# Hand-synchronised five-engine kernel for a deformable-convolution and top-2 mixture-of-experts block: first full version

A Trainium2 kernel in raw Bass, reviewed for correctness before it was run.

## The reference

~~~python
import numpy as np
import jax
import jax.numpy as jnp
def _softmax(x, axis=-1):
    return jax.nn.softmax(x, axis=axis)
def _gelu(x):
    return jax.nn.gelu(x, approximate=True)
def _silu(x):
    return jax.nn.silu(x)
def _sigmoid(x):
    return jax.nn.sigmoid(x)
def _layernorm(x, axis=-1, eps=1e-05):
    m = jnp.mean(x, axis=axis, keepdims=True)
    v = jnp.var(x, axis=axis, keepdims=True)
    return (x - m) / jnp.sqrt(v + eps)
def _scatter_add(tgt, idx, src, axis=0):
    return tgt.at[idx].add(src)
def _segment_sum(src, seg, n):
    return jax.ops.segment_sum(src, seg, n)
kernel_name = 'mk_metaformer_d1_conv_nchw256_r4_8d0fac'
def setup_inputs(seed: int=0):
    np.random.seed(seed)
    _w = jnp.asarray
    def _rec_inputs():
        import jax
        import jax.numpy as jnp
        _gk = jax.random.key(seed)
        x = -0.0002928 + 1 * jax.random.normal(jax.random.fold_in(_gk, 1), (4, 64, 16, 16), jnp.float32)
        return x
    x = _rec_inputs()
    def _L0_conv_setup():
        import jax, jax.numpy as jnp
        import numpy as np
        K_SIZE = 3
        STRIDE = 1
        DIL = 1
        PAD = (K_SIZE - 1) // 2 * DIL
        OFF_PAD = (K_SIZE - 1) // 2
        KK = K_SIZE * K_SIZE
        def _bilinear_sample(x, ys, xs):
            B, C, H, W = x.shape
            _, K, Ho, Wo = ys.shape
            y0 = jnp.floor(ys)
            x0 = jnp.floor(xs)
            y1, x1 = (y0 + 1.0, x0 + 1.0)
            wy1 = ys - y0
            wy0 = 1.0 - wy1
            wx1 = xs - x0
            wx0 = 1.0 - wx1
            x_flat = x.reshape(B, C, H * W)
            def gather_term(yi, xi, wt):
                valid = (yi >= 0) & (yi < H) & (xi >= 0) & (xi < W)
                yc = jnp.clip(yi, 0, H - 1).astype(jnp.int32)
                xc = jnp.clip(xi, 0, W - 1).astype(jnp.int32)
                idx = (yc * W + xc).reshape(B, -1)
                g = jax.vmap(lambda xf, i: xf[:, i])(x_flat, idx)
                w = (wt * valid.astype(wt.dtype)).reshape(B, 1, -1)
                return g * w
            out = gather_term(y0, x0, wy0 * wx0) + gather_term(y0, x1, wy0 * wx1) + gather_term(y1, x0, wy1 * wx0) + gather_term(y1, x1, wy1 * wx1)
            return out.reshape(B, C, K, Ho, Wo)
        def _dcn_v2(x, w_off, b_off, w_dcn):
            B, C, H, W = x.shape
            om = jax.lax.conv_general_dilated(x, w_off, (STRIDE, STRIDE), [(OFF_PAD, OFF_PAD)] * 2, dimension_numbers=('NCHW', 'OIHW', 'NCHW')) + b_off[None, :, None, None]
            offset = om[:, :2 * KK]
            mask = jax.nn.sigmoid(om[:, 2 * KK:])
            Ho, Wo = (offset.shape[2], offset.shape[3])
            off = offset.reshape(B, KK, 2, Ho, Wo)
            off_y, off_x = (off[:, :, 0], off[:, :, 1])
            kh = (jnp.arange(KK) // K_SIZE).astype(jnp.float32)
            kw = (jnp.arange(KK) % K_SIZE).astype(jnp.float32)
            py = (jnp.arange(Ho) * STRIDE - PAD).astype(jnp.float32)
            px = (jnp.arange(Wo) * STRIDE - PAD).astype(jnp.float32)
            ys = py[None, None, :, None] + (kh * DIL)[None, :, None, None] + off_y
            xs = px[None, None, None, :] + (kw * DIL)[None, :, None, None] + off_x
            sampled = _bilinear_sample(x, ys, xs)
            sampled = sampled * mask[:, None]
            w = w_dcn.reshape(w_dcn.shape[0], C, KK)
            return jnp.einsum('bckhw,ock->bohw', sampled, w)
        key = jax.random.key(seed)
        k1, k2, k3, k4 = jax.random.split(key, 4)
        B, C, H, W = (4, 64, 16, 16)
        O = 64
        x = jax.random.normal(k1, (B, C, H, W), jnp.float32)
        w_off = jax.random.normal(k2, (3 * KK, C, K_SIZE, K_SIZE), jnp.float32) * 0.01
        b_off = jax.random.normal(k3, (3 * KK,), jnp.float32) * 0.01
        w_dcn = jax.random.normal(k4, (O, C, K_SIZE, K_SIZE), jnp.float32) * (1.0 / np.sqrt(C * KK))
        return {'x': x, 'w_off': w_off, 'b_off': b_off, 'w_dcn': w_dcn}
    _L0_conv_all = _L0_conv_setup()
    _L0_conv_in = {k: v for k, v in _L0_conv_all.items() if k in ('w_off', 'b_off', 'w_dcn')}
    del _L0_conv_all
    def _L0_ffn_setup():
        import jax, jax.numpy as jnp
        import numpy as np
        TOP_K = 2
        key = jax.random.key(seed)
        ks = jax.random.split(key, 4)
        B, L, D, H, E = (8, 1024, 64, 256, 8)
        s = 0.02
        return {'x': jax.random.normal(ks[0], (B, L, D), jnp.float32), 'Wg': jax.random.normal(ks[1], (D, E), jnp.float32) * s, 'bg': jnp.zeros((E,), jnp.float32), 'W1': jax.random.normal(ks[2], (E, D, H), jnp.float32) * s, 'b1': jnp.zeros((E, H), jnp.float32), 'W2': jax.random.normal(ks[3], (E, H, D), jnp.float32) * s, 'b2': jnp.zeros((E, D), jnp.float32)}
    _L0_ffn_all = _L0_ffn_setup()
    _L0_ffn_in = {k: v for k, v in _L0_ffn_all.items() if k in ('Wg', 'bg', 'W1', 'b1', 'W2', 'b2')}
    del _L0_ffn_all
    return {'x': x, 'L0_conv_w_off': _L0_conv_in['w_off'], 'L0_conv_b_off': _L0_conv_in['b_off'], 'L0_conv_w_dcn': _L0_conv_in['w_dcn'], 'L0_ffn_Wg': _L0_ffn_in['Wg'], 'L0_ffn_bg': _L0_ffn_in['bg'], 'L0_ffn_W1': _L0_ffn_in['W1'], 'L0_ffn_b1': _L0_ffn_in['b1'], 'L0_ffn_W2': _L0_ffn_in['W2'], 'L0_ffn_b2': _L0_ffn_in['b2']}
def reference(x, L0_conv_w_off, L0_conv_b_off, L0_conv_w_dcn, L0_ffn_Wg, L0_ffn_bg, L0_ffn_W1, L0_ffn_b1, L0_ffn_W2, L0_ffn_b2):
    import jax
    import jax.numpy as jnp
    def _L0_conv_ref(x, w_off, b_off, w_dcn):
        import jax, jax.numpy as jnp
        import numpy as np
        K_SIZE = 3
        STRIDE = 1
        DIL = 1
        PAD = (K_SIZE - 1) // 2 * DIL
        OFF_PAD = (K_SIZE - 1) // 2
        KK = K_SIZE * K_SIZE
        def _bilinear_sample(x, ys, xs):
            B, C, H, W = x.shape
            _, K, Ho, Wo = ys.shape
            y0 = jnp.floor(ys)
            x0 = jnp.floor(xs)
            y1, x1 = (y0 + 1.0, x0 + 1.0)
            wy1 = ys - y0
            wy0 = 1.0 - wy1
            wx1 = xs - x0
            wx0 = 1.0 - wx1
            x_flat = x.reshape(B, C, H * W)
            def gather_term(yi, xi, wt):
                valid = (yi >= 0) & (yi < H) & (xi >= 0) & (xi < W)
                yc = jnp.clip(yi, 0, H - 1).astype(jnp.int32)
                xc = jnp.clip(xi, 0, W - 1).astype(jnp.int32)
                idx = (yc * W + xc).reshape(B, -1)
                g = jax.vmap(lambda xf, i: xf[:, i])(x_flat, idx)
                w = (wt * valid.astype(wt.dtype)).reshape(B, 1, -1)
                return g * w
            out = gather_term(y0, x0, wy0 * wx0) + gather_term(y0, x1, wy0 * wx1) + gather_term(y1, x0, wy1 * wx0) + gather_term(y1, x1, wy1 * wx1)
            return out.reshape(B, C, K, Ho, Wo)
        def _dcn_v2(x, w_off, b_off, w_dcn):
            B, C, H, W = x.shape
            om = jax.lax.conv_general_dilated(x, w_off, (STRIDE, STRIDE), [(OFF_PAD, OFF_PAD)] * 2, dimension_numbers=('NCHW', 'OIHW', 'NCHW')) + b_off[None, :, None, None]
            offset = om[:, :2 * KK]
            mask = jax.nn.sigmoid(om[:, 2 * KK:])
            Ho, Wo = (offset.shape[2], offset.shape[3])
            off = offset.reshape(B, KK, 2, Ho, Wo)
            off_y, off_x = (off[:, :, 0], off[:, :, 1])
            kh = (jnp.arange(KK) // K_SIZE).astype(jnp.float32)
            kw = (jnp.arange(KK) % K_SIZE).astype(jnp.float32)
            py = (jnp.arange(Ho) * STRIDE - PAD).astype(jnp.float32)
            px = (jnp.arange(Wo) * STRIDE - PAD).astype(jnp.float32)
            ys = py[None, None, :, None] + (kh * DIL)[None, :, None, None] + off_y
            xs = px[None, None, None, :] + (kw * DIL)[None, :, None, None] + off_x
            sampled = _bilinear_sample(x, ys, xs)
            sampled = sampled * mask[:, None]
            w = w_dcn.reshape(w_dcn.shape[0], C, KK)
            return jnp.einsum('bckhw,ock->bohw', sampled, w)
        return _dcn_v2(x, w_off, b_off, w_dcn)
    def _L0_ffn_ref(x, Wg, bg, W1, b1, W2, b2):
        import jax, jax.numpy as jnp
        import numpy as np
        TOP_K = 2
        B, L, D = x.shape
        E = W1.shape[0]
        xf = x.reshape(-1, D)
        gate_logits = xf @ Wg + bg
        top_w, top_i = jax.lax.top_k(gate_logits, TOP_K)
        top_w = jax.nn.softmax(top_w, axis=-1)
        w_dense = jnp.sum(jax.nn.one_hot(top_i, E, dtype=xf.dtype) * top_w[..., None], axis=1)
        out = jnp.zeros_like(xf)
        for e in range(E):
            h = jax.nn.gelu(xf @ W1[e] + b1[e], approximate=False)
            out = out + w_dense[:, e:e + 1] * (h @ W2[e] + b2[e])
        return out.reshape(B, L, D)
    def _gn(v, G=32, eps=1e-05):
        B_, C_, H_, W_ = v.shape
        g = v.reshape(B_, G, C_ // G, H_, W_)
        m = jnp.mean(g, axis=(2, 3, 4), keepdims=True)
        s = jnp.var(g, axis=(2, 3, 4), keepdims=True)
        return ((g - m) / jnp.sqrt(s + eps)).reshape(v.shape)
    def _ln_c(v, eps=1e-06):
        m = jnp.mean(v, axis=1, keepdims=True)
        s = jnp.var(v, axis=1, keepdims=True)
        return (v - m) / jnp.sqrt(s + eps)
    def _ln_t(v, eps=1e-05):
        m = jnp.mean(v, axis=-1, keepdims=True)
        s = jnp.var(v, axis=-1, keepdims=True)
        return (v - m) / jnp.sqrt(s + eps)
    def _to_tokens(v):
        B_, C_, H_, W_ = v.shape
        return v.reshape(B_, C_, H_ * W_).transpose(0, 2, 1)
    def _from_tokens(t, like):
        B_, C_, H_, W_ = like.shape
        return t.transpose(0, 2, 1).reshape(B_, C_, H_, W_)
    x = x + _L0_conv_ref(_ln_c(x), L0_conv_w_off, L0_conv_b_off, L0_conv_w_dcn)
    t = _to_tokens(x)
    t = t + _L0_ffn_ref(_ln_t(t), L0_ffn_Wg, L0_ffn_bg, L0_ffn_W1, L0_ffn_b1, L0_ffn_W2, L0_ffn_b2)
    x = _from_tokens(t, x)
    return x
_drawn_inputs = setup_inputs
def setup_inputs(seed=0):
    import zlib
    import numpy as np
    out = dict(_drawn_inputs(seed))
    spreads = {'L0_ffn_bg': (0.0, 0.1), 'L0_ffn_b1': (0.0, 0.711), 'L0_ffn_b2': (0.0, 0.1)}
    factors = {'L0_conv_b_off': 8.0, 'L0_ffn_W1': 3.224, 'L0_ffn_W2': 2.67}
    for name, (base, spread) in spreads.items():
        noise = np.random.default_rng([zlib.crc32(name.encode()), seed]).standard_normal(out[name].shape)
        drawn = base * np.exp(spread * noise) if base else spread * noise
        out[name] = jnp.asarray(drawn.astype(out[name].dtype))
    for name, factor in factors.items():
        out[name] = (out[name] * factor).astype(out[name].dtype)
    return out
~~~

## The kernel

A first version; none has passed the check yet.

The kernel computes the whole block in one launch: channel norm, 3x3 deformable convolution as hat-weight matrices times a value matrix, residual, token norm, and a top-2 mixture of eight experts. Matmul operands are split into float32r high and low parts so that fast matmuls keep close to fp32 accuracy. A 46-slot software pipeline lets the sampling of one image overlap the offsets of the next and the expert work of earlier ones. Semaphores order every hand-over, with PSUM bank reuse tracked by `take` and `released` on the tensor engine.

~~~python
from contextlib import ExitStack
import concourse.bass as bass
from concourse import mybir
F32 = mybir.dt.float32
F32R = mybir.dt.float32r
I32 = mybir.dt.int32
U32 = mybir.dt.uint32
ACT = mybir.ActivationFunctionType
ALU = mybir.AluOpType
P = 128
NB, C, H, W = 4, 64, 16, 16
HW = H * W
NT = HW // P
KS = 3
TAPS = KS * KS
OM = 3 * TAPS
O = 64
E, HID = 8, 256
HC = HID // P
PAIRS = E // 2
ST = HW // P
RPT = P // W
HP, WP = H + 2, W + 2
GROUP = 3
UNITS = TAPS // GROUP
SLOTS = NB * TAPS
STEPS = E * HC
CHAIN = 4
TAIL = 9
V_PIECES = [(st, lo, n) for st in range(ST) for lo, n in ((0, 5), (5, 4))]
LN_C_EPS, LN_T_EPS = 1e-6, 1e-5
AT_RING, A_RING, H_RING, TMP_RING = 3, 3, 3, 4
def tasks(slot):
    b, k = divmod(slot, TAPS)
    found = []
    n, after = b + 1, b - 1
    if n < NB:
        found += {0: [("conv", n)], 1: [("offsets", n)], 2: [("mask", n)]}.get(k, [])
        if 3 <= k < 3 + len(V_PIECES):
            found.append(("value", n, k - 3))
    if 0 <= after < NB:
        found += {0: [("residual", after)], 1: [("stats", after)], 2: [("norm", after)],
                  3: [("stack", after)], 4: [("gate", after)], 5: [("top", after)],
                  6: [("weights", after)], 7: [("spread", after, 0)],
                  8: [("spread", after, 1)]}.get(k, [])
    return found
def ffn_steps(slot):
    b, k = divmod(slot - TAPS - CHAIN, TAPS)
    if b < 0 or b >= NB:
        return []
    if b == NB - 1:
        ends = [0, 2, 4, 5, 8, STEPS]
        return [(b, i) for i in range(ends[k], ends[k + 1])] if k < len(ends) - 1 else []
    return [(b, i) for i in range(STEPS * k // TAPS, STEPS * (k + 1) // TAPS)]
LAST_SLOT = NB * TAPS + TAPS
def metaformer_kernel(nc, x_tok, x_ch, w_off, b_off, w_dcn, wg, bg, w1, b1, w2, b2, out):
    ctx = ExitStack()
    with ctx:
        def sb(name, shape, dt=F32):
            return ctx.enter_context(nc.sbuf_tensor(name, shape, dt))
        def ps(name):
            return ctx.enter_context(nc.psum_tensor(name, [P, 512], F32))
        def sem(name):
            return ctx.enter_context(nc.semaphore(name))
        xt = sb("xt", [P, NB * NT, C])
        xc = sb("xc", [C, NB, HW])
        woff_raw = sb("woff_raw", [P, TAPS, OM])
        wdcn_raw = sb("wdcn_raw", [P, TAPS, O])
        w1_raw = sb("w1_raw", [P, E, HID])
        wg_raw = sb("wg_raw", [P, E])
        boff_bc = sb("boff_bc", [P, OM])
        bg_bc = sb("bg_bc", [P, E])
        b1_col = sb("b1_col", [P, STEPS])
        b2_col = sb("b2_col", [P, PAIRS])
        w2_sb = sb("w2_sb", [P, E, HC, O])
        woff = sb("woff", [P, TAPS, 2 * OM], F32R)
        wdcn_hi = sb("wdcn_hi", [P, TAPS, O], F32R)
        wdcn_lo = sb("wdcn_lo", [P, TAPS, O], F32R)
        w1_hi = sb("w1_hi", [P, E, HID], F32R)
        w1_lo = sb("w1_lo", [P, E, HID], F32R)
        wg_hl = sb("wg_hl", [P, 2 * E], F32R)
        ident = sb("ident", [P, P])
        fold = sb("fold", [P, O])
        sel_f = sb("sel_f", [2 * E, PAIRS, 2, O])
        sel = sb("sel", [2 * E, PAIRS, 2 * O], F32R)
        grid = sb("grid", [P, W])
        eight = sb("eight", [P, E])
        power = sb("power", [P, NB * NT])
        pidx = sb("pidx", [P, 1], I32)
        prow_i = sb("prow_i", [P, 1], I32)
        pcol_i = sb("pcol_i", [P, 1], I32)
        prow = sb("prow", [P, 1])
        pcol = sb("pcol", [P, 1])
        tapyx = sb("tapyx", [P, 2 * TAPS])
        base = sb("base", [P, NT, OM])
        st1 = sb("st1", [P, NB * NT, 6])
        mv1 = sb("mv1", [P, NB * NT, 2])
        ve1 = sb("ve1", [P, NB * NT])
        rs1 = sb("rs1", [P, NB * NT])
        xn1 = sb("xn1", [P, NB * NT, C])
        xn1_hl = sb("xn1_hl", [P, NB * NT, 2 * C], F32R)
        xpad = sb("xpad", [P, NB, HP, WP], F32R)
        xflat = sb("xflat", [P, NB, HW], F32R)
        om_sb = sb("om_sb", [2 * OM, 2, HW])
        pos_a = sb("pos_a", [P, NT, OM])
        pos = sb("pos", [P, 2, NT, OM])
        tanh_m = sb("tanh_m", [P, 2, NT, TAPS])
        mask = sb("mask", [P, 2, NT, TAPS])
        dist = sb("dist", [P, NT, 2 * TAPS, W])
        adist = sb("adist", [P, NT, 2 * TAPS, W])
        hats = sb("hats", [P, 2, NT, 2 * TAPS, W])
        haty = sb("haty", [P, 2, NT, TAPS, W])
        at = sb("at", [P, AT_RING, NT, GROUP, HW])
        a_hi = sb("a_hi", [P, A_RING, ST, HW], F32R)
        a_lo = sb("a_lo", [P, A_RING, ST, HW], F32R)
        v_hl = sb("v_hl", [P, NB, ST, TAPS, 2 * O], F32R)
        c1 = sb("c1", [O, 2, HW])
        c2 = sb("c2", [O, 2, HW])
        t1 = sb("t1", [O, NB, HW])
        st2 = sb("st2", [P, NT, 6])
        mv2 = sb("mv2", [P, 2, NT, 2])
        ve2 = sb("ve2", [P, 2, NT])
        rs2 = sb("rs2", [P, 2, NT])
        xn2 = sb("xn2", [P, NT, C])
        xn2_hl = sb("xn2_hl", [P, NT, 2 * C], F32R)
        x2s = sb("x2s", [P, 2, HW], F32R)
        lg_sb = sb("lg_sb", [2 * E, HW])
        lg_a = sb("lg_a", [P, NT, E])
        logit = sb("logit", [P, NT, E])
        top = sb("top", [P, NT, 8])
        topi = sb("topi", [P, NT, 8], U32)
        topf = sb("topf", [P, NT, 2])
        diff = sb("diff", [P, NT])
        tanh_d = sb("tanh_d", [P, NT])
        pw = sb("pw", [P, NT, 2])
        onehot = sb("onehot", [P, NT, 2, E])
        gated = sb("gated", [P, NT, 2, E])
        wd = sb("wd", [P, NT, E])
        wd_hl = sb("wd_hl", [P, NT, 2 * E], F32R)
        wt = sb("wt", [2 * E, HW], F32R)
        spread = sb("spread", [P, 2, PAIRS, HW])
        hid = sb("hid", [P, H_RING, HW])
        tmp = sb("tmp", [P, TMP_RING, HW])
        ya = sb("ya", [P, 3, HW])
        fin = sb("fin", [O, NB, HW])
        bank_t = [ps("bank_t0"), ps("bank_t1")]
        bank_o = ps("bank_o")
        bank_p = ps("bank_p")
        bank_c = ps("bank_c")
        bank_h = [ps("bank_h0"), ps("bank_h1")]
        bank_y = ps("bank_y")
        V0_BANKS = [bank_c, bank_y, bank_o, bank_h[1]]
        ld_xt0, ld_xt1, ld_xc, ld_woff, ld_wdcn = (sem(n) for n in ("ld_xt0", "ld_xt1", "ld_xc", "ld_woff", "ld_wdcn"))
        ld_w1, ld_w2, ld_wg, ld_boff, ld_bias = (sem(n) for n in ("ld_w1", "ld_w2", "ld_wg", "ld_boff", "ld_bias"))
        pool_const = sem("pool_const")
        base_ready, woff_ready, wdcn_ready, wg_ready, w1_ready, fold_ready, sel_ready = (
            sem(n) for n in ("base_ready", "woff_ready", "wdcn_ready", "wg_ready", "w1_ready", "fold_ready", "sel_ready"))
        dve_chain, act_chain, pool_chain = sem("dve_chain"), sem("act_chain"), sem("pool_chain")
        var1, rstd1, xn1_ready, xn1T, xpad_ready, xflat_ready = (
            sem(n) for n in ("var1", "rstd1", "xn1_ready", "xn1T", "xpad_ready", "xflat_ready"))
        om_done, om_saved, omT, pos_ready, tanh_done, dist_ready, hats_ready, haty_ready = (
            sem(n) for n in ("om_done", "om_saved", "omT", "pos_ready", "tanh_done", "dist_ready", "hats_ready", "haty_ready"))
        v_done, v_hi, v_lo = sem("v_done"), sem("v_hi"), sem("v_lo")
        at_dve, at_pool = sem("at_dve"), sem("at_pool")
        tap_T, tap_hi, tap_lo, tap_mm = sem("tap_T"), sem("tap_hi"), sem("tap_lo"), sem("tap_mm")
        lo_half, t1_ready, t1T, var2, rstd2, xn2_ready, xn2T, x2s_ready = (
            sem(n) for n in ("lo_half", "t1_ready", "t1T", "var2", "rstd2", "xn2_ready", "xn2T", "x2s_ready"))
        lg_done, lg_saved, lgT, diff_ready, tanh_d_done, wd_ready, wdT, wt_ready, spread_done, spread_ready = (
            sem(n) for n in ("lg_done", "lg_saved", "lgT", "diff_ready", "tanh_d_done", "wd_ready", "wdT", "wt_ready",
                             "spread_done", "spread_ready"))
        h_done, h_ready, y_done, tmp_ready, ya_ready, fold_done, fin_ready, stored = (
            sem(n) for n in ("h_done", "h_ready", "y_done", "tmp_ready", "ya_ready", "fold_done", "fin_ready", "stored"))
        CONSTS = 8
        block = ctx.enter_context(nc.Block())
        @block.sync
        def _(sp):
            sp.dma_start(xt[:, 0:NT, :], x_tok[:, 0:NT, :]).then_inc(ld_xt0, 16)
            sp.dma_start(xt[:, NT:, :], x_tok[:, NT:, :]).then_inc(ld_xt1, 16)
            sp.dma_start(boff_bc[:, :], b_off.partition_broadcast(P)).then_inc(ld_boff, 16)
            for half in range(2):
                sp.dma_start(wdcn_raw[half * C:(half + 1) * C, :, :], w_dcn).then_inc(ld_wdcn, 16)
            sp.dma_start(xc[:, :, :], x_ch).then_inc(ld_xc, 16)
            for half in range(2):
                sp.dma_start(wg_raw[half * C:(half + 1) * C, :], wg).then_inc(ld_wg, 16)
            sp.dma_start(bg_bc[:, :], bg.partition_broadcast(P)).then_inc(ld_bias, 16)
            sp.dma_start(b1_col[:, :], b1).then_inc(ld_bias, 16)
            sp.dma_start(b2_col[:, :], b2).then_inc(ld_bias, 16)
            for half in range(2):
                sp.dma_start(w1_raw[half * C:(half + 1) * C, :, :], w1).then_inc(ld_w1, 16)
            sp.dma_start(w2_sb[:, :, :, :], w2).then_inc(ld_w2, 16)
            for b in range(NB):
                sp.wait_ge(fin_ready, b + 1)
                sp.dma_start(out[b], fin[:, b, :]).then_inc(stored, 16)
            sp.wait_ge(stored, 16 * NB)
        @block.gpsimd
        def _(pool):
            pool.memset(ident[:, :], 0.0).then_inc(pool_const, 1)
            pool.wait_ge(pool_const, 1)
            pool.affine_select(out=ident[:, :], in_=ident[:, :], compare_op=ALU.not_equal, fill=1.0, base=0,
                               pattern=[[-1, P]], channel_multiplier=1).then_inc(pool_const, 1)
            pool.memset(power[:, :], -0.5).then_inc(pool_const, 1)
            pool.iota(pidx[:, :], pattern=[[0, 1]], base=0, channel_multiplier=1).then_inc(pool_const, 1)
            pool.iota(grid[:, :], pattern=[[1, W]], base=0, channel_multiplier=0,
                      allow_small_or_imprecise_dtypes=True).then_inc(pool_const, 1)
            pool.iota(tapyx[:, 0:TAPS], pattern=[[1, KS], [0, KS]], base=-1, channel_multiplier=0,
                      allow_small_or_imprecise_dtypes=True).then_inc(pool_const, 1)
            pool.iota(tapyx[:, TAPS:], pattern=[[0, KS], [1, KS]], base=-1, channel_multiplier=0,
                      allow_small_or_imprecise_dtypes=True).then_inc(pool_const, 1)
            pool.memset(xpad[:, :, :, :].bitcast(F32), 0.0).then_inc(pool_const, 1)
            def rstd(var, src, dst, n, ready):
                pool.wait_ge(var, n)
                pool.wait_ge(pool_const, 3)
                pool.tensor_tensor(dst, src, power[:, 0:src.shape[1]], ALU.pow).then_inc(ready, 1)
            rstd(var1, ve1[:, 0:NT], rs1[:, 0:NT], 1, rstd1)
            rstd(var1, ve1[:, NT:], rs1[:, NT:], 2, rstd1)
            pool.iota(eight[:, :], pattern=[[1, E]], base=0, channel_multiplier=0,
                      allow_small_or_imprecise_dtypes=True).then_inc(sel_ready, 1)
            pool.memset(sel_f[:, :, :, :], 0.0).then_inc(pool_chain, 1)
            for i, row in enumerate((0, -E)):
                pool.wait_ge(pool_chain, i + 1)
                last = pool.affine_select(out=sel_f[:, :, :, :], in_=sel_f[:, :, :, :], compare_op=ALU.not_equal, fill=1.0,
                                          base=row, pattern=[[-2, PAIRS], [-1, 2], [0, O]], channel_multiplier=1)
                last.then_inc(pool_chain, 1)
            pool.wait_ge(pool_chain, 3)
            pool.tensor_copy(sel[:, :, :], sel_f[:, :, :, :].rearrange("r j e o -> r j (e o)")).then_inc(sel_ready, 1)
            def product(u):
                b, g = divmod(u, UNITS)
                if g == 0:
                    pool.wait_ge(haty_ready, b + 1)
                if u >= AT_RING:
                    pool.wait_ge(tap_T, GROUP * (u - AT_RING + 1))
                ks = slice(g * GROUP, (g + 1) * GROUP)
                pool.tensor_tensor(
                    at[:, u % AT_RING, 1, :, :].rearrange("p k (y x) -> p k y x", x=W),
                    haty[:, b % 2, 1, ks, :].unsqueeze(3).broadcast_to([P, GROUP, H, W]),
                    hats[:, b % 2, 1, TAPS + g * GROUP:TAPS + (g + 1) * GROUP, :].unsqueeze(2).broadcast_to([P, GROUP, H, W]),
                    ALU.mult).then_inc(at_pool, 1)
            product(0)
            pool.wait_ge(ld_w1, 32)
            for e in range(E):
                pool.tensor_copy(w1_hi[:, e, :], w1_raw[:, e, :]).then_inc(pool_chain, 1)
                if e in (0, 4):
                    product(1 + e // 4)
                pool.wait_ge(pool_chain, 4 + e)
                pool.tensor_tensor(w1_lo[:, e, :], w1_raw[:, e, :], w1_hi[:, e, :].bitcast(F32), ALU.subtract).then_inc(w1_ready, 1)
            for slot in range(LAST_SLOT + 1):
                if slot % GROUP == 0 and UNITS <= slot // GROUP + 1 < NB * UNITS:
                    product(slot // GROUP + 1)
                for task, b, *_ in tasks(slot):
                    if task == "stats":
                        rstd(var2, ve2[:, b % 2, :], rs2[:, b % 2, :], b + 1, rstd2)
                for b, i in ffn_steps(slot):
                    j = i // (2 * HC)
                    if i % (2 * HC) == 2 * HC - 1 and j > 0:
                        pool.wait_ge(tmp_ready, PAIRS * b + j + 1)
                        if j > 1:
                            pool.wait_ge(ya_ready, (PAIRS - 1) * b + j - 1)
                        elif b > 0:
                            pool.wait_ge(fold_done, b)
                        prev = tmp[:, 0, :] if j == 1 else ya[:, j - 2, :]
                        pool.tensor_tensor(ya[:, j - 1, :], prev, tmp[:, j, :], ALU.add).then_inc(ya_ready, 1)
        @block.scalar
        def _(act):
            for half in range(2):
                act.dma_start(woff_raw[half * C:(half + 1) * C, :, :], w_off).then_inc(ld_woff, 16)
            act.wait_ge(pool_const, 3)
            act.activation(tanh_d[:, 0:1], power[:, 0:1], ACT.Tanh).then_inc(act_chain, 1)
            chain = [1]
            def chained(ins):
                chain[0] += 1
                ins.then_inc(act_chain, 1)
                act.wait_ge(act_chain, chain[0])
            def pad_image(b, bank, col):
                act.wait_ge(xn1T, b + 1)
                act.wait_ge(pool_const, CONSTS)
                act.activation(xpad[:, b, 1:1 + H, 1:1 + W],
                               bank[:, col:col + HW].rearrange("p (y x) -> p y x", x=W), ACT.Copy).then_inc(xpad_ready, 1)
                act.activation(xflat[:, b, :], bank[:, col:col + HW], ACT.Copy).then_inc(xflat_ready, 1)
            def save_offsets(b):
                act.wait_ge(om_done, b + 1)
                act.activation(om_sb[:, b % 2, :], bank_p[0:2 * OM, 0:HW], ACT.Copy).then_inc(om_saved, 1)
            def hat_steps(b):
                act.wait_ge(pos_ready, b + 1)
                act.activation(tanh_m[:, b % 2, :, :], pos[:, b % 2, :, 2 * TAPS:], ACT.Tanh, scale=0.5).then_inc(tanh_done, 1)
                act.wait_ge(dist_ready, b + 1)
                chained(act.activation(adist[:, :, :, :], dist[:, :, :, :], ACT.Abs))
                act.activation(hats[:, b % 2, :, :, :], adist[:, :, :, :], ACT.Relu, bias=1.0, scale=-1.0).then_inc(hats_ready, 1)
            def value_hi(b, piece):
                st, k0, n = V_PIECES[piece]
                bank = V0_BANKS[piece] if b == 0 else bank_p
                act.wait_ge(v_done, len(V_PIECES) * b + piece + 1)
                act.activation(v_hl[:, b, st, k0:k0 + n, 0:O], bank[:, 0:n * O].rearrange("p (k o) -> p k o", o=O),
                               ACT.Copy).then_inc(v_hi, 1)
            pad_image(0, bank_p, 0)
            save_offsets(0)
            hat_steps(0)
            for piece in range(len(V_PIECES)):
                value_hi(0, piece)
            pad_image(1, bank_h[0], 0)
            pad_image(2, bank_h[0], HW)
            pad_image(3, bank_h[1], 0)
            for slot in range(LAST_SLOT + 1):
                if slot < SLOTS:
                    act.wait_ge(tap_T, slot + 1)
                    if slot >= A_RING:
                        act.wait_ge(tap_mm, slot - A_RING + 1)
                    act.activation(a_hi[:, slot % A_RING, :, :].rearrange("p s t -> p (s t)"), bank_t[slot % 2][:, :],
                                   ACT.Copy).then_inc(tap_hi, 1)
                for task, b, *more in tasks(slot):
                    if task == "conv":
                        save_offsets(b)
                    elif task == "offsets":
                        hat_steps(b)
                    elif task == "value":
                        value_hi(b, *more)
                    elif task == "residual":
                        act.wait_ge(tap_mm, TAPS * (b + 1))
                        if b >= 2:
                            act.wait_ge(t1_ready, b - 1)
                        act.activation(c1[:, b % 2, :], bank_o[O:2 * O, 0:HW], ACT.Copy).then_inc(lo_half, 1)
                    elif task == "stack":
                        act.wait_ge(xn2T, b + 1)
                        if b >= 2:
                            act.wait_ge(h_done, STEPS * (b - 1))
                        act.activation(x2s[:, b % 2, :], bank_c[:, 0:HW], ACT.Copy).then_inc(x2s_ready, 1)
                    elif task == "gate":
                        act.wait_ge(lg_done, b + 1)
                        act.activation(lg_sb[:, :], bank_c[0:2 * E, 0:HW], ACT.Copy).then_inc(lg_saved, 1)
                    elif task == "top":
                        act.wait_ge(diff_ready, b + 1)
                        act.activation(tanh_d[:, :], diff[:, :], ACT.Tanh, scale=0.5).then_inc(tanh_d_done, 1)
                    elif task == "weights":
                        act.wait_ge(wdT, b + 1)
                        act.activation(wt[:, :], bank_c[0:2 * E, 0:HW], ACT.Copy).then_inc(wt_ready, 1)
                    elif task == "spread":
                        half, = more
                        act.wait_ge(spread_done, 2 * b + half + 1)
                        if b >= 2:
                            act.wait_ge(tmp_ready, PAIRS * (b - 1))
                        act.activation(spread[:, b % 2, 2 * half:2 * half + 2, :].rearrange("p j t -> p (j t)"),
                                       bank_c[:, :], ACT.Copy).then_inc(spread_ready, 1)
                for b, i in ffn_steps(slot):
                    n = STEPS * b + i
                    act.wait_ge(h_done, n + 1)
                    if n == 0:
                        act.wait_ge(ld_bias, 48)
                    if n >= H_RING:
                        act.wait_ge(y_done, n - H_RING + 1)
                    act.activation(hid[:, n % H_RING, :], bank_h[n % 2][:, 0:HW], ACT.Gelu, bias=b1_col[:, i:i + 1]).then_inc(h_ready, 1)
        @block.vector
        def _(dve):
            chain = [0]
            def chained(ins):
                chain[0] += 1
                ins.then_inc(dve_chain, 1)
                dve.wait_ge(dve_chain, chain[0])
            def norm_stats(tiles, ready):
                for t in tiles:
                    last = dve.bn_stats(st1[:, t, :], xt[:, t, :])
                chained(last)
                for t in tiles:
                    last = dve.bn_aggr(mv1[:, t, :], st1[:, t, :])
                chained(last)
                a, z = tiles[0], tiles[-1] + 1
                dve.tensor_scalar(ve1[:, a:z], mv1[:, a:z, 1], LN_C_EPS, None, ALU.add).then_inc(ready, 1)
            def norm_apply(tiles, n):
                dve.wait_ge(rstd1, n)
                for t in tiles:
                    last = dve.tensor_scalar(xn1[:, t, :], xt[:, t, :], mv1[:, t, 0:1], rs1[:, t:t + 1], ALU.subtract, ALU.mult)
                chained(last)
                a, z = tiles[0], tiles[-1] + 1
                chained(dve.tensor_copy(xn1_hl[:, a:z, 0:C], xn1[:, a:z, :]))
                dve.tensor_tensor(xn1_hl[:, a:z, C:], xn1[:, a:z, :], xn1_hl[:, a:z, 0:C].bitcast(F32),
                                  ALU.subtract).then_inc(xn1_ready, 1)
            def make_base():
                dve.wait_ge(pool_const, 7)
                dve.tensor_scalar(prow_i[:, :], pidx[:, :], 4, None, ALU.arith_shift_right)
                chained(dve.tensor_scalar(pcol_i[:, :], pidx[:, :], W - 1, None, ALU.bitwise_and))
                dve.tensor_copy(prow[:, :], prow_i[:, :])
                chained(dve.tensor_copy(pcol[:, :], pcol_i[:, :]))
                dve.wait_ge(ld_boff, 16)
                chained(dve.tensor_scalar(tapyx[:, 0:TAPS], tapyx[:, 0:TAPS], prow[:, 0:1], None, ALU.add))
                chained(dve.tensor_scalar(tapyx[:, TAPS:], tapyx[:, TAPS:], pcol[:, 0:1], None, ALU.add))
                for j in range(NT):
                    dve.tensor_scalar(base[:, j, 0:TAPS], tapyx[:, 0:TAPS], float(j * RPT), None, ALU.add)
                    dve.tensor_copy(base[:, j, TAPS:2 * TAPS], tapyx[:, TAPS:])
                    last = dve.memset(base[:, j, 2 * TAPS:], 0.0)
                chained(last)
                dve.tensor_tensor(base[:, :, :], base[:, :, :], boff_bc[:, :].unsqueeze(1).broadcast_to([P, NT, OM]),
                                  ALU.add).then_inc(base_ready, 1)
            def positions(b):
                dve.wait_ge(omT, b + 1)
                chained(dve.tensor_tensor(pos_a[:, :, :], bank_p[:, 0:NT * 2 * OM].rearrange("p (j m) -> p j m", j=NT)[:, :, 0:OM],
                                          base[:, :, :], ALU.add))
                dve.tensor_tensor(pos[:, b % 2, :, :], bank_p[:, 0:NT * 2 * OM].rearrange("p (j m) -> p j m", j=NT)[:, :, OM:],
                                  pos_a[:, :, :], ALU.add).then_inc(pos_ready, 1)
                dve.wait_ge(pos_ready, b + 1)
                if b > 0:
                    dve.wait_ge(hats_ready, b)
                dve.tensor_tensor(dist[:, :, :, :],
                                  pos[:, b % 2, :, 0:2 * TAPS].unsqueeze(3).broadcast_to([P, NT, 2 * TAPS, W]),
                                  grid[:, :].unsqueeze(1).unsqueeze(1).broadcast_to([P, NT, 2 * TAPS, W]),
                                  ALU.subtract).then_inc(dist_ready, 1)
            def masked_hats(b):
                dve.wait_ge(tanh_done, b + 1)
                chained(dve.tensor_scalar(mask[:, b % 2, :, :], tanh_m[:, b % 2, :, :], 0.5, 0.5, ALU.mult, ALU.add))
                dve.wait_ge(hats_ready, b + 1)
                dve.tensor_tensor(haty[:, b % 2, :, :, :], hats[:, b % 2, :, 0:TAPS, :],
                                  mask[:, b % 2, :, :].unsqueeze(3).broadcast_to([P, NT, TAPS, H]), ALU.mult).then_inc(haty_ready, 1)
            def product(u):
                b, g = divmod(u, UNITS)
                if g == 0:
                    dve.wait_ge(haty_ready, b + 1)
                if u >= AT_RING:
                    dve.wait_ge(tap_T, GROUP * (u - AT_RING + 1))
                ks = slice(g * GROUP, (g + 1) * GROUP)
                dve.tensor_tensor(
                    at[:, u % AT_RING, 0, :, :].rearrange("p k (y x) -> p k y x", x=W),
                    haty[:, b % 2, 0, ks, :].unsqueeze(3).broadcast_to([P, GROUP, H, W]),
                    hats[:, b % 2, 0, TAPS + g * GROUP:TAPS + (g + 1) * GROUP, :].unsqueeze(2).broadcast_to([P, GROUP, H, W]),
                    ALU.mult).then_inc(at_dve, 1)
            def value_lo(b, piece):
                st, k0, n = V_PIECES[piece]
                bank = V0_BANKS[piece] if b == 0 else bank_p
                dve.wait_ge(v_hi, len(V_PIECES) * b + piece + 1)
                dve.tensor_tensor(v_hl[:, b, st, k0:k0 + n, O:], bank[:, 0:n * O].rearrange("p (k o) -> p k o", o=O),
                                  v_hl[:, b, st, k0:k0 + n, 0:O].bitcast(F32), ALU.subtract).then_inc(v_lo, 1)
            def split(hi, lo, raw, ready):
                chained(dve.tensor_copy(hi, raw))
                dve.tensor_tensor(lo, raw, hi.bitcast(F32), ALU.subtract).then_inc(ready, 1)
            first, rest = list(range(NT)), list(range(NT, NB * NT))
            dve.wait_ge(ld_xt0, 16)
            norm_stats(first, var1)
            dve.wait_ge(ld_woff, 32)
            split(woff[:, :, 0:OM], woff[:, :, OM:], woff_raw[:, :, :], woff_ready)
            norm_apply(first, 1)
            make_base()
            dve.wait_ge(ld_wdcn, 32)
            split(wdcn_hi[:, :, :], wdcn_lo[:, :, :], wdcn_raw[:, :, :], wdcn_ready)
            dve.wait_ge(base_ready, 1)
            positions(0)
            dve.wait_ge(ld_xt1, 16)
            norm_stats(rest, var1)
            masked_hats(0)
            product(0)
            for piece in range(len(V_PIECES)):
                value_lo(0, piece)
            norm_apply(rest, 2)
            product(1)
            product(2)
            dve.wait_ge(ld_wg, 32)
            split(wg_hl[:, 0:E], wg_hl[:, E:], wg_raw[:, :], wg_ready)
            dve.tensor_copy(fold[0:O, :], ident[0:O, 0:O])
            dve.tensor_copy(fold[O:, :], ident[O:, O:]).then_inc(fold_ready, 1)
            for slot in range(LAST_SLOT + 1):
                if slot < SLOTS:
                    dve.wait_ge(tap_hi, slot + 1)
                    dve.tensor_tensor(a_lo[:, slot % A_RING, :, :].rearrange("p s t -> p (s t)"), bank_t[slot % 2][:, :],
                                      a_hi[:, slot % A_RING, :, :].bitcast(F32).rearrange("p s t -> p (s t)"),
                                      ALU.subtract).then_inc(tap_lo, 1)
                if slot % GROUP == 0 and UNITS <= slot // GROUP + 1 < NB * UNITS:
                    product(slot // GROUP + 1)
                for task, b, *more in tasks(slot):
                    if task == "offsets":
                        positions(b)
                    elif task == "mask":
                        masked_hats(b)
                    elif task == "value":
                        value_lo(b, *more)
                    elif task == "residual":
                        if b == 0:
                            dve.wait_ge(ld_xc, 16)
                        dve.wait_ge(lo_half, b + 1)
                        chained(dve.tensor_tensor(c2[:, b % 2, :], c1[:, b % 2, :], xc[:, b, :], ALU.add))
                        dve.tensor_tensor(t1[:, b, :], bank_o[0:O, 0:HW], c2[:, b % 2, :], ALU.add).then_inc(t1_ready, 1)
                    elif task == "stats":
                        dve.wait_ge(t1T, b + 1)
                        for j in range(NT):
                            last = dve.bn_stats(st2[:, j, :], bank_c[:, j * O:(j + 1) * O])
                        chained(last)
                        for j in range(NT):
                            last = dve.bn_aggr(mv2[:, b % 2, j, :], st2[:, j, :])
                        chained(last)
                        dve.tensor_scalar(ve2[:, b % 2, :], mv2[:, b % 2, :, 1], LN_T_EPS, None, ALU.add).then_inc(var2, 1)
                    elif task == "norm":
                        dve.wait_ge(rstd2, b + 1)
                        for j in range(NT):
                            last = dve.tensor_scalar(xn2[:, j, :], bank_c[:, j * O:(j + 1) * O], mv2[:, b % 2, j, 0:1],
                                                     rs2[:, b % 2, j:j + 1], ALU.subtract, ALU.mult)
                        chained(last)
                        if b > 0:
                            dve.wait_ge(xn2T, b)
                        split(xn2_hl[:, :, 0:C], xn2_hl[:, :, C:], xn2[:, :, :], xn2_ready)
                    elif task == "top":
                        dve.wait_ge(lgT, b + 1)
                        if b == 0:
                            dve.wait_ge(ld_bias, 48)
                        lg = bank_c[:, 0:NT * 2 * E].rearrange("p (j m) -> p j m", j=NT)
                        chained(dve.tensor_tensor(lg_a[:, :, :], lg[:, :, 0:E],
                                                  bg_bc[:, :].unsqueeze(1).broadcast_to([P, NT, E]), ALU.add))
                        chained(dve.tensor_tensor(logit[:, :, :], lg[:, :, E:], lg_a[:, :, :], ALU.add))
                        for j in range(NT):
                            last = dve.max(top[:, j, :], logit[:, j, :])
                        chained(last)
                        dve.tensor_tensor(diff[:, :], top[:, :, 0], top[:, :, 1], ALU.subtract).then_inc(diff_ready, 1)
                        for j in range(NT):
                            last = dve.max_index(topi[:, j, :], top[:, j, :], logit[:, j, :])
                        chained(last)
                        chained(dve.tensor_copy(topf[:, :, :], topi[:, :, 0:2]))
                        if b == 0:
                            dve.wait_ge(sel_ready, 1)
                        dve.tensor_tensor(onehot[:, :, :, :], eight[:, :].unsqueeze(1).unsqueeze(1).broadcast_to([P, NT, 2, E]),
                                          topf[:, :, :].unsqueeze(3).broadcast_to([P, NT, 2, E]), ALU.is_equal)
                        dve.wait_ge(tanh_d_done, b + 1)
                        dve.tensor_scalar(pw[:, :, 0], tanh_d[:, :], 0.5, 0.5, ALU.mult, ALU.add)
                        chained(dve.tensor_scalar(pw[:, :, 1], tanh_d[:, :], -0.5, 0.5, ALU.mult, ALU.add))
                        chained(dve.tensor_tensor(gated[:, :, :, :], onehot[:, :, :, :],
                                                  pw[:, :, :].unsqueeze(3).broadcast_to([P, NT, 2, E]), ALU.mult))
                        chained(dve.tensor_tensor(wd[:, :, :], gated[:, :, 0, :], gated[:, :, 1, :], ALU.add))
                        split(wd_hl[:, :, 0:E], wd_hl[:, :, E:], wd[:, :, :], wd_ready)
                for b, i in ffn_steps(slot):
                    if i % (2 * HC) == 2 * HC - 1:
                        j = i // (2 * HC)
                        dve.wait_ge(y_done, STEPS * b + i + 1)
                        dve.wait_ge(spread_ready, 2 * b + j // 2 + 1)
                        if b > 0:
                            dve.wait_ge(ya_ready, (PAIRS - 1) * (b - 1) + max(j, 1))
                        dve.scalar_tensor_tensor(tmp[:, j, :], bank_y[:, 0:HW], b2_col[:, j:j + 1], spread[:, b % 2, j, :],
                                                 ALU.add, ALU.mult).then_inc(tmp_ready, 1)
                    if i == STEPS - 1:
                        dve.wait_ge(fold_done, b + 1)
                        dve.tensor_tensor(fin[:, b, :], bank_c[0:O, 0:HW], t1[:, b, :], ALU.add).then_inc(fin_ready, 1)
        @block.tensor
        def _(pe):
            released = {}
            def take(name, sem_, value):
                if name in released:
                    pe.wait_ge(*released[name])
                released[name] = (sem_, value)
            def transpose_xn(b, bank, col):
                pe.wait_ge(xn1_ready, 1 if b == 0 else 2)
                for j in range(NT):
                    last = pe.transpose(bank[:, col + j * P:col + (j + 1) * P], xn1_hl[:, NT * b + j, :].bitcast(F32), ident[:, :])
                last.then_inc(xn1T, 1)
            def conv(b):
                take("p", om_saved, b + 1)
                pe.wait_ge(xpad_ready, b + 1)
                for k in range(TAPS):
                    ky, kx = divmod(k, KS)
                    last = pe.matmul(bank_p[0:2 * OM, 0:HW], woff[:, k, :], xpad[:, b, ky:ky + H, kx:kx + W],
                                     start=(k == 0), stop=(k == TAPS - 1))
                last.then_inc(om_done, 1)
            def transpose_om(b):
                take("p", pos_ready, b + 1)
                for j in range(NT):
                    last = pe.transpose(bank_p[:, j * 2 * OM:(j + 1) * 2 * OM], om_sb[:, b % 2, j * P:(j + 1) * P],
                                        ident[0:2 * OM, 0:2 * OM])
                last.then_inc(omT, 1)
            def value(b, piece):
                st, k0, n = V_PIECES[piece]
                count = len(V_PIECES) * b + piece + 1
                if b == 0:
                    bank = V0_BANKS[piece]
                    released[("c", "y", "o", "h1")[piece]] = (v_lo, count)
                else:
                    bank = bank_p
                    take("p", v_lo, count)
                pe.wait_ge(wdcn_ready, 1)
                pe.wait_ge(xflat_ready, b + 1)
                src = xflat[:, b, st * P:(st + 1) * P]
                pe.matmul(bank[:, 0:n * O], src, wdcn_hi[:, k0:k0 + n, :], start=True, stop=False)
                pe.matmul(bank[:, 0:n * O], src, wdcn_lo[:, k0:k0 + n, :], start=False, stop=True).then_inc(v_done, 1)
            pe.wait_ge(pool_const, 2)
            released["p"] = (xflat_ready, 1)
            transpose_xn(0, bank_p, 0)
            pe.wait_ge(woff_ready, 1)
            conv(0)
            transpose_om(0)
            for piece in range(len(V_PIECES)):
                value(0, piece)
            transpose_xn(1, bank_h[0], 0)
            pe.wait_ge(xflat_ready, 2)
            transpose_xn(2, bank_h[0], HW)
            pe.wait_ge(v_lo, len(V_PIECES))
            transpose_xn(3, bank_h[1], 0)
            def sample(slot):
                b, k = divmod(slot, TAPS)
                pe.wait_ge(tap_lo, slot + 1)
                if k == 0:
                    pe.wait_ge(v_lo, len(V_PIECES) * (b + 1))
                    if b > 0:
                        pe.wait_ge(t1_ready, b)
                for st in range(ST):
                    for part in (a_hi, a_lo):
                        last = pe.matmul(bank_o[:, 0:HW], v_hl[:, b, st, k, :], part[:, slot % A_RING, st, :],
                                         start=(k == 0 and st == 0 and part is a_hi),
                                         stop=(k == TAPS - 1 and st == ST - 1 and part is a_lo))
                last.then_inc(tap_mm, 1)
            def hidden(b, i):
                n = STEPS * b + i
                e, c = divmod(i, HC)
                if n == 0:
                    pe.wait_ge(w1_ready, E)
                    pe.wait_ge(xflat_ready, NB)
                if i == 0:
                    pe.wait_ge(x2s_ready, b + 1)
                if n >= 2:
                    pe.wait_ge(h_ready, n - 1)
                pe.matmul(bank_h[n % 2][:, 0:HW], w1_hi[:, e, c * P:(c + 1) * P], x2s[:, b % 2, :], start=True, stop=False)
                pe.matmul(bank_h[n % 2][:, 0:HW], w1_lo[:, e, c * P:(c + 1) * P], x2s[:, b % 2, :], start=False, stop=True).then_inc(h_done, 1)
            def expert_out(n):
                b, i = divmod(n, STEPS)
                e, c = divmod(i, HC)
                if n == 0:
                    pe.wait_ge(ld_w2, 16)
                if i % (2 * HC) == 0:
                    take("y", tmp_ready, PAIRS * b + i // (2 * HC) + 1)
                pe.wait_ge(h_ready, n + 1)
                half = O * (e % 2)
                pe.matmul(bank_y[half:half + O, 0:HW], w2_sb[:, e, c, :], hid[:, n % H_RING, :],
                          start=(c == 0), stop=(c == HC - 1)).then_inc(y_done, 1)
                if i == STEPS - 1:
                    take("c", fin_ready, b + 1)
                    pe.wait_ge(ya_ready, (PAIRS - 1) * (b + 1))
                    pe.wait_ge(fold_ready, 1)
                    pe.matmul(bank_c[0:O, 0:HW], fold[:, :], ya[:, PAIRS - 2, :], start=True, stop=True).then_inc(fold_done, 1)
            pending = []
            for slot in range(LAST_SLOT + 1):
                if slot < SLOTS:
                    if slot % GROUP == 0:
                        pe.wait_ge(at_dve, slot // GROUP + 1)
                        pe.wait_ge(at_pool, slot // GROUP + 1)
                    if slot >= 2:
                        pe.wait_ge(tap_lo, slot - 1)
                    for st in range(ST):
                        for j in range(NT):
                            last = pe.transpose(bank_t[slot % 2][:, st * HW + j * P:st * HW + (j + 1) * P],
                                                at[:, slot // GROUP % AT_RING, j, slot % GROUP, st * P:(st + 1) * P], ident[:, :])
                    last.then_inc(tap_T, 1)
                if 1 <= slot <= SLOTS:
                    sample(slot - 1)
                for task, b, *more in tasks(slot):
                    if task == "conv":
                        conv(b)
                    elif task == "offsets":
                        pe.wait_ge(om_saved, b + 1)
                        transpose_om(b)
                    elif task == "value":
                        value(b, *more)
                    elif task == "stats":
                        take("c", xn2_ready, b + 1)
                        pe.wait_ge(t1_ready, b + 1)
                        for j in range(NT):
                            last = pe.transpose(bank_c[:, j * O:(j + 1) * O], t1[:, b, j * P:(j + 1) * P], ident[0:O, 0:O])
                        last.then_inc(t1T, 1)
                    elif task == "stack":
                        take("c", x2s_ready, b + 1)
                        pe.wait_ge(xn2_ready, b + 1)
                        for j in range(NT):
                            last = pe.transpose(bank_c[:, j * P:(j + 1) * P], xn2_hl[:, j, :].bitcast(F32), ident[:, :])
                        last.then_inc(xn2T, 1)
                    elif task == "gate":
                        take("c", lg_saved, b + 1)
                        pe.wait_ge(wg_ready, 1)
                        pe.wait_ge(x2s_ready, b + 1)
                        pe.matmul(bank_c[0:2 * E, 0:HW], wg_hl[:, :], x2s[:, b % 2, :], start=True, stop=True).then_inc(lg_done, 1)
                    elif task == "top":
                        pe.wait_ge(lg_saved, b + 1)
                        take("c", wd_ready, b + 1)
                        for j in range(NT):
                            last = pe.transpose(bank_c[:, j * 2 * E:(j + 1) * 2 * E], lg_sb[:, j * P:(j + 1) * P], ident[0:2 * E, 0:2 * E])
                        last.then_inc(lgT, 1)
                    elif task == "weights":
                        take("c", wt_ready, b + 1)
                        pe.wait_ge(wd_ready, b + 1)
                        for j in range(NT):
                            last = pe.transpose(bank_c[0:2 * E, j * P:(j + 1) * P], wd_hl[:, j, :].bitcast(F32), ident[:, :])
                        last.then_inc(wdT, 1)
                    elif task == "spread":
                        half, = more
                        take("c", spread_ready, 2 * b + half + 1)
                        pe.wait_ge(wt_ready, b + 1)
                        pe.wait_ge(sel_ready, 2)
                        for j in range(2):
                            last = pe.matmul(bank_c[:, j * HW:(j + 1) * HW], sel[:, 2 * half + j, :], wt[:, :], start=True, stop=True)
                        last.then_inc(spread_done, 1)
                for b, i in ffn_steps(slot):
                    hidden(b, i)
                    pending.append(STEPS * b + i)
                    if len(pending) > 1:
                        expert_out(pending.pop(0))
            while pending:
                expert_out(pending.pop(0))
def kernel(**inputs):
    import numpy as np
    import concourse.bacc as bacc
    from concourse.bass_utils import run_bass_kernel_spmd
    x = np.asarray(inputs["x"])
    w_off = np.asarray(inputs["L0_conv_w_off"])
    b_off = np.asarray(inputs["L0_conv_b_off"])
    order = np.concatenate([np.arange(TAPS) * 2, np.arange(TAPS) * 2 + 1, np.arange(2 * TAPS, 3 * TAPS)])
    arrays = {
        "x_tok": x.reshape(NB, C, NT, P).transpose(3, 0, 2, 1).reshape(P, NB * NT, C),
        "x_ch": x.reshape(NB, C, HW).transpose(1, 0, 2),
        "w_off": w_off[order].reshape(OM, C, TAPS).transpose(1, 2, 0),
        "b_off": b_off[order],
        "w_dcn": np.asarray(inputs["L0_conv_w_dcn"]).reshape(O, C, TAPS).transpose(1, 2, 0),
        "wg": np.asarray(inputs["L0_ffn_Wg"]),
        "bg": np.asarray(inputs["L0_ffn_bg"]),
        "w1": np.asarray(inputs["L0_ffn_W1"]).transpose(1, 0, 2),
        "b1": np.asarray(inputs["L0_ffn_b1"]).reshape(STEPS, P).T,
        "w2": np.asarray(inputs["L0_ffn_W2"]).reshape(E, HC, P, O).transpose(2, 0, 1, 3),
        "b2": np.asarray(inputs["L0_ffn_b2"]).reshape(PAIRS, 2 * O).T,
    }
    arrays = {f"in_{n}": np.ascontiguousarray(a) for n, a in arrays.items()}
    nc = bacc.Bacc("TRN2", target_bir_lowering=False, num_devices=1)
    args = [nc.dram_tensor(n, a.shape, mybir.dt.from_np(a.dtype), kind="ExternalInput").ap() for n, a in arrays.items()]
    out = nc.dram_tensor("out_0", (NB, C, HW), F32, kind="ExternalOutput").ap()
    metaformer_kernel(nc, *args, out)
    r = run_bass_kernel_spmd(nc, [arrays], core_ids=[0])
    return r.results[0]["out_0"].reshape(NB, C, H, W)
~~~

## The check

The check is the build for the chip, then a run in the instruction-level simulator with its race detector on. The run must end, and the outputs must be finite and agree with the reference within bounds. The ways it can end:

A. it passes
B. a data race: two accesses to the same memory (SBUF, PSUM or DRAM) that nothing orders, a PSUM bank conflict among them
C. a semaphore race: a wait that different increments can meet, or an increment or clear that is not ordered with a wait and can change what the wait sees
D. deadlock or hang: instructions wait on each other for ever, whether the build finds the cycle, the simulator stops, or the run times out
E. NaN or inf turns up in an output or on the way
F. wrong values: finite, but they differ from the reference by more than the check allows
G. a read of memory that was never written or still holds another tile's data, or an access out of bounds
H. the build refuses the kernel: no space, an operand or instruction that the hardware rules do not allow, or a check of the builder such as low-precision accumulation
I. the chip stops the program with an error

## The review, before the run

**PSUM banks.** All eight are used.
- `bank_t`: PE, then ACT (`tap_hi`), then DVE (`tap_lo`). PE returns two slots later after `pe.wait_ge(tap_lo, slot - 1)`. Safe.
- `bank_p`: `take("p", …)` chains `xflat_ready`, `om_saved`, `pos_ready`, `v_lo`. Each release is the last reader's increment.
- `bank_c`: the order is stats, stack, gate, (fold of the previous image), top, weights, spread, spread. For the first three images, the fold for image b falls in slot 22+9b, after the gate of b+1. It waits on `lg_saved`, and the next `top` waits on `fin_ready`. Norm's second read of `bank_c` is protected by `xn2_ready`.
- `bank_o`: ACT reads the upper half, `lo_half` orders the DVE read, and `sample` at k=0 waits `t1_ready`.
- `bank_y`: the two experts of a pair use disjoint 64-partition halves. By the Trainium skill's PSUM page, start flags in different quadrants are independent. Reuse waits on `tmp_ready`.
- `bank_h`: `hidden` waits `h_ready >= n-1`. Prologue use is closed by `xflat_ready >= NB`, `xflat_ready >= 2` and `v_lo >= 4`.

**Deadlock.** `expert_out` trails `hidden` by one step, so DVE can end slot s waiting on PE work of slot s+1.
- Steps 7, 11 and 15 end their slots (17, 19, 21 plus 9b). The following PE slot needs only work that DVE issued by slot s, such as `tap_lo` and products.
- Step 3 in slot 15+9b also needs `spread_ready` from slot 16+9b. PE reaches that using only DVE work already produced, such as the wd and `tap_lo`.
- Last image: DVE in slot 41 waits for the spread of slot 43. PE slots 42 and 43 need `wd_ready`, incremented earlier in DVE's slot 41. `expert_out(52)` follows the spread in slot 43.
- Final fold: `y_done` rises before PE waits on `ya_ready`, so DVE, Pool and PE proceed in turn.

No cycle found.

**Counts.** `pool_const` reaches 8 in program order. `pool_chain` is 3 before the w1 loop, matching `4 + e`. `act_chain` starts at 1 for the table warm-up. `ya_ready` rises 3 per image and `max(j, 1)` names the right reader of each `tmp` row. DMA semaphores shared by several loads or stores are waited only at their full totals (32, 48, 64).

**Buffer reuse.** The `at` ring waits `tap_T >= 3(u-2)`. The `a_hi` ring waits `tap_mm`, and `a_lo` inherits that through `tap_hi`. `hats` and `haty` of image b-2 are still read by Pool. The overwriting ACT and DVE have waited on a tap whose transpose required `at_pool`, so the order is transitive. `hid`, `spread`, `x2s`, `c1`, `lg_sb`, `wt` and `wd_hl` all have such an edge.

**Same-engine dependencies.** DVE's read-after-write pairs go through `chained` or a self-wait. `onehot` is covered by the chained `pw` write. ACT chains `adist`. Pool waits between `w1_hi` and `w1_lo`.

**Layouts and maths.** The offset reorder, tap grid, token index j·128+p, duplicated weight rows for high/low channels, the `sel` pattern and b2 pairing agree with the reference. `relu(1-|d|)` reproduces bilinear weights including invalid corners. Softmax over two logits is the sigmoid of `diff`. Borders of `xpad` are zeroed before ACT fills the interior. PSUM columns are written before they are read.

**Space and instruction shapes.** SBUF is about 181 KiB per partition, inside the roughly 208 KiB usable by the Trainium skill's SBUF page. Elementwise operands have at most three free dimensions. No VectorE instruction has two PSUM inputs.

**Least trusted place.** `pool.memset(xpad[:, :, :, :].bitcast(F32), 0.0)` puts plain fp32 into a float32r matmul operand, whereas `sel` is carefully converted by a copy. A builder rule on float32r producers could refuse it. Two lesser builder doubts are Pool `ALU.pow` and a 3x3 iota pattern into a nine-column output. After those comes a race through a long transitive chain.

A 0.60, B 0.09, C 0.03, D 0.04, E 0.01, F 0.05, G 0.02, H 0.15, I 0.01

Forecast: A

## The result

The version passed the check.

## Why

The pass shows that the build accepted the kernel, that the race detector found nothing on this run, and that the outputs were finite and within bounds. No run leaves a guard out, so every "would have broken" below is a reading of the code and was not run.

**`bank_p` at the start.** `pad_image` makes two ACT copies out of the same bank: the first raises `xpad_ready`, the second `xflat_ready`. `conv(0)` waits on `xpad_ready` for its operand. The line `released["p"] = (xflat_ready, 1)` makes `take` wait for the second copy as well. With only the `xpad_ready` wait, the convolution could write `bank_p` while ACT still reads it.

**`bank_c`, shared by seven uses after the first value piece.** That piece only sets the first release. Each of the seven goes through `take("c", ...)`, which waits on a semaphore raised by the previous user's last reader or by later work on that reader's engine. The fold of image b enters in slot 22+9b for the first three images, between `gate` and `top` of image b+1. It waits on `lg_saved`, and the following `top` waits on `fin_ready`. The last image's fold comes after the slot loop and waits on its second `spread_ready`.

**The PE-DVE cycle.** For image 0, step 15 is in slot 21, but `expert_out(15)` is issued in PE slot 22.
- DVE in slot 21 waits for `y_done` 16, and PE reaches that matmul without needing later DVE work.
- PE then waits on `ya_ready` 3. DVE writes `tmp`, Pool adds it, PE folds, and DVE's `fold_done` wait ends.
- The order holds because `y_done` is raised before PE waits on `ya_ready`.

**The last image.** `ends = [0, 2, 4, 5, 8, STEPS]` gives steps 2 and 3 to slot 41 and only step 4 to slot 42.
- DVE in slot 41 waits on `spread_ready` 7, which follows PE's spread in slot 43.
- `expert_out(52)`, which needs `tmp_ready` 13, is issued in slot 43 after that spread.
- Had slot 42 held steps 4 and 5, `expert_out(52)` would come before the spread in PE order. PE would wait on `tmp`, and DVE on a spread that PE had not reached: a deadlock.

**Rings and double buffers.** `product` waits for `GROUP * (u - AT_RING + 1)` on `tap_T`, which counts transposed taps, before rewriting an `at` slot. ACT waits for `slot - A_RING + 1` on `tap_mm` before rewriting `a_hi`, and `a_lo` inherits this through `tap_hi`. `hats` and `haty` of image b-2 are protected transitively, since the tap already waited on needed `at_pool`.

**`tmp`.** The wait with `max(j, 1)` names the right reader but is redundant. DVE already waited on `fold_done` for the previous image, and that fold waited on all three of its `ya_ready` increments.

**Shared DMA semaphores.** `ld_woff`, `ld_wdcn`, `ld_wg` and `ld_w1` are waited at 32, and `ld_bias` at 48, so no partial count is trusted.

**Numbers.** High and low parts are kept for normalised inputs, for the offset, convolution, gate and first expert weights, for sampling matrices and values, and for the gate weights of each token. Their products are summed inside a matmul, in PSUM or afterwards on DVE. The second expert layer, `w2_sb` times `hid`, stays in fp32. The hat `relu(1-|d|)` gives the bilinear weights, and a corner outside the image has no column in `grid`, so it adds nothing. `sel` selects rows r and r+8, so both parts of a gate weight reach its pair.

**Builder questions.** The fp32 memset of `xpad` through a bitcast, `ALU.pow` on Pool and the 3x3 iota pattern were all accepted.

The evidence does not settle how far the outputs were from the bound, how close any token's second and third logits come, or which of the waits are needed.

## On a chip

ScalarE functions are table approximations with a per-function error budget, and nothing shown says how the simulator's `Gelu` and `Tanh`, its float32r rounding or Pool's `pow` compare with silicon. A small difference in the mask's `Tanh`, in the rounding or in `pow` could flip a close top-2 choice. No chip run is shown, so values and timing on hardware remain open.

## The review in hindsight

The forecast was right. Its most useful part was the deadlock section, which placed the trailing `expert_out` in slots and followed the cross-engine chain by slot number. Its line "`expert_out(52)` follows the spread in slot 43" settles a tight spot in the schedule.

The place it trusted least, the fp32 memset into `xpad`, was accepted. Giving H 0.15 was a fair reserve, since nothing in the code could close that question.

There are two small gaps. The review says `max(j, 1)` "names the right reader of each `tmp` row" without noticing that the earlier `fold_done` wait already orders that reuse, so this guard carries less than it appears to. It also says the maths agrees with the reference but does not weigh the top-2 selection, where an error in a logit could change which experts are used. The code splits the gate operands into high and low parts, and naming that would have covered the rounding of the gate matmul, though not errors already present in its input.

## What to carry to other kernels

In a hand-scheduled pipeline where one engine's work trails another's by a step, write out which slot issues each producer and check that its engine can reach it without waiting, directly or through other engines, on work that comes after the wait for it; irregular schedules for the last item need their own count. When one engine raises two semaphores for two reads of a bank, the next writer must wait for the later one or for something ordered after it. For a DMA semaphore shared by several loads in flight together, wait only for the full total, because the Trainium skill's "DMA: Bandwidth & Descriptors" page says an intermediate value does not tell which bytes have landed.
